# A change to a kernel

A Trainium2 kernel in raw Bass. Each change is traced through the code before it is run; then its result is given, and at the end why.

## The inputs

From the reference program:

~~~python
kernel_name = 'mk_decoder_preln_d1_seqx_r8_92eac3'
~~~

The reference program's inputs, by name, type and shape:

~~~text
x: float32 [16, 256, 128]
ctx_1024: float32 [16, 64, 128]
mask_BxSxS2_ik1: int32 [16, 256, 64]
L0_attn_W_q: float32 [128, 128]
L0_attn_W_k: float32 [128, 128]
L0_attn_W_v: float32 [128, 128]
L0_attn_W_out: float32 [128, 128]
L0_xattn_Wq: float32 [1024, 128]
L0_xattn_bq: float32 [1024]
L0_xattn_Wk: float32 [1024, 128]
L0_xattn_bk: float32 [1024]
L0_xattn_Wv: float32 [1024, 128]
L0_xattn_bv: float32 [1024]
L0_xattn_Wo: float32 [128, 1024]
L0_xattn_bo: float32 [128]
L0_ffn_w_router: float32 [8, 128]
L0_ffn_w1: float32 [8, 512, 128]
L0_ffn_b1: float32 [8, 512]
L0_ffn_w2: float32 [8, 128, 512]
L0_ffn_b2: float32 [8, 128]
~~~

## The kernel

This version passes the check below. Parts that the changes do not touch are left out, as marked.

~~~python
from contextlib import ExitStack
import concourse.bass as bass
import concourse.mybir as mybir
import numpy as np
F32, F32R, BF16 = mybir.dt.float32, mybir.dt.float32r, mybir.dt.bfloat16
I32, U32 = mybir.dt.int32, mybir.dt.uint32
ALU, ACT, AX = mybir.AluOpType, mybir.ActivationFunctionType, mybir.AxisListType
P = 128
NB, S, D = 16, 256, 128
ST = S // P
NH, DK = 16, 8
T2, DX = 64, 64
NX = 16
NPAIR = NX // 2
NE, FF = 8, 512
FB = FF // P
NPIECE = 3
ROWS = NPIECE * NPIECE * DK
EPS = 1e-5
# ... lines 20 to 36 stand in the diff
    def step(self, engine, stage, make, after=(), sem=None, add=1, apart=False):
        sem = sem or f"{engine}_{stage}"
        self.counts[sem] = self.counts.get(sem, 0) + add
        self.queues.setdefault(engine, []).append((list(after), make, sem, add, self.LEAD[stage], apart))
        return Done(sem, self.LEAD[stage], self.counts[sem])
    def dma(self, engine, stage, name, make, after=()):
        return self.step(engine, stage, make, after, f"dma_{name}", 16)
    def emit(self, eng, queue, sems, j, looped, spare=None):
        passed = {}
        for after, make, sem, add, lead, apart in queue:
            waits = 0
            for d in after:
                if d is None or (not looped and j + d.lead < 0):
                    continue
                k = self.per_batch[d.sem]
                count = k if d.count == END else d.count
                if passed.get((d.sem, d.lead), 0) >= count:
                    continue
                passed[d.sem, d.lead] = count
                eng.wait_ge(sems[d.sem], j * k + (d.lead * k + count))
                waits += 1
            if apart and looped and waits:
                eng.memset(spare, 0.0)
            make(eng, j + lead).then_inc(sems[sem], add)
def layer_norm(plan, stage, x, out, stats, moments, rstd, half, after, free):
# ... lines 62 to 69 left out
    def normalise(v, b):
        for n in range(ST):
            last = v.tensor_scalar(out[:, n, :], x[:, n, :], moments[:, n, 0:1], rstd[:, n:n + 1],
                                   ALU.subtract, ALU.mult)
        return last
    t = plan.step("vector", stage, statistics, after)
    t = plan.step("vector", stage, aggregate, [t], apart=True)
    t = plan.step("vector", stage, lambda v, b: v.tensor_scalar(
        rstd[:, :], moments[:, :, 1], EPS, None, ALU.add), [t])
    t = plan.step("gpsimd", stage, lambda g, b: g.tensor_tensor(
        rstd[:, :], rstd[:, :], half[:, :], ALU.pow), [t])
    return plan.step("vector", stage, normalise, [t, *free])
def transpose_tiles(plan, stage, dst, src, ident, after):
    def make(pe, b):
        for n in range(ST):
            last = pe.transpose(dst[:, n * P:(n + 1) * P], src[:, n, :], ident[:, :])
        return last
    return plan.step("tensor", stage, make, after)
def three_passes(pe, out, w_hi, w_lo, x_hi, x_lo, stop=True):
    pe.matmul(out, w_hi, x_hi, start=True, stop=False)
    pe.matmul(out, w_hi, x_lo, start=False, stop=False)
    return pe.matmul(out, w_lo, x_hi, start=False, stop=stop)
def f32(ap):
    return ap.bitcast(F32)
def build(nc, x, ctx_t, mask, attn_w, xq, xk, xv, xo, xbias, bo, w_router, w1, b1, w2, b2, out):
    stack = ExitStack()
    with stack:
# ... lines 97 to 102 left out
        a_all = dram("a_all", [NB, P, NX * T2], F32)
        u_all = dram("u_all", [NB, P, NPAIR * D], F32)
        r_all = dram("r_all", [NPIECE, NB, NX, T2], BF16)
        parts_dram = dram("parts_dram", [2, NPIECE, P, S], BF16)
        big = [psum(f"big{n}", [P, 2 * 512]) for n in range(3)]
        small = [psum(f"small{n}", [P, 512]) for n in range(2)]
        ident = sb("ident", [P, P])
# ... lines 110 to 112 left out
        iota8 = sb("iota8", [P, NE])
        iota_i = sb("iota_i", [P, NE], I32)
# ... lines 115 to 118 left out
        bo_all = sb("bo_all", [P, D])
        wr = sb("wr", [P, NE])
        w1_hi = sb("w1_hi", [P, NE, FF], F32R)
        w1_lo = sb("w1_lo", [P, NE, FF], F32R)
        w2_sb = sb("w2_sb", [P, NE, FB, D])
        b1_sb = sb("b1_sb", [P, NE * FB])
        b2_sb = sb("b2_sb", [NE, D])
        with ExitStack() as temporary:
            once(nc, temporary, sb, big, small, locals())
        main(nc, stack, sb, big, small, locals())
def once(nc, temporary, sb_, big, small, g):
    def sb(name, shape, dt=F32):
        return sb_(name, shape, dt, temporary)
    ident, w1_hi, w1_lo = g["ident"], g["w1_hi"], g["w1_lo"]
    wqk_raw = sb("wqk_raw", [P, 2, P])
    w1_raw = sb("w1_raw", [P, NE // 2, FF])
    ctx = sb("ctx", [P, NB * T2])
    xw = {n: sb(f"{n}_sb", [DX, NX, D]) for n in ("xq", "xk", "xv", "xo")}
    xb = sb("xb_sb", [DX, 3, NX])
    bv_cols = sb("bv_cols", [DX, NX, T2])
    bqk = sb("bqk", [DX, NX])
    ones_col = sb("ones_col", [DX, 1])
    gt = sb("gt", [P, NX, D])
    hh = sb("hh", [P, 2, NPAIR, D])
    vecs = sb("vecs", [P, 2, NX])
    beta = sb("beta", [NX, 1])
    u_bias = sb("u_bias", [P, NPAIR * D])
    r_f = sb("r_f", [NX, NB * T2])
    r_rest = sb("r_rest", [NX, NB * T2])
    r_parts = sb("r_parts", [NX, NPIECE, NB * T2], BF16)
    stage_buf = [sb(f"stage_buf{n}", [P, NB // 2, 1024]) for n in range(2)]
    plan = Plan()
    queues = plan.start()
    def load(name, dst, src, engine="sync"):
        return plan.dma(engine, "W", name, lambda e, b: e.dma_start(dst, src))
    W = lambda engine, make, after=(): plan.step(engine, "W", make, after)
# ... lines 155 to 164 left out
    load("rest", g["b1_sb"][:, :], g["b1"])
    load("rest", g["b2_sb"][:, :], g["b2"])
    got_w1 = load("w1", w1_raw[:, :, :], g["w1"][:, 0:NE // 2, :])
    got_rest = load("rest", g["w2_sb"][:, :, :, :], g["w2"])
    t = W("gpsimd", lambda e, b: e.memset(ident[:, :], 0.0))
    got_ident = W("gpsimd", lambda e, b: e.affine_select(
        out=ident[:, :], in_=ident[:, :], compare_op=ALU.not_equal, fill=1.0, base=0,
        pattern=[[-1, P]], channel_multiplier=1), [t])
    t = W("gpsimd", lambda e, b: e.iota(g["iota_i"][:, :], pattern=[[1, NE]], base=0, channel_multiplier=0))
# ... lines 174 to 179 left out
    turn = 0
    got_g = []
    for h0 in range(0, NX, 4):
        def fold(pe, b, h0=h0, dst=small[turn % 2]):
            for h in range(h0, h0 + 4):
                last = pe.matmul(dst[:, (h - h0) * D:(h - h0 + 1) * D], xw["xk"][:, h, :], xw["xq"][:, h, :],
                                 start=True, stop=True)
            return last
        t = W("tensor", fold, [got_xk, got_xq, small_free[turn % 2]])
# ... lines 189 to 209 left out
    for half in range(2):
        cols = slice(half * 512, half * 512 + 512)
# ... lines 212 to 223 left out
    for p in range(NPIECE):
        plan.dma("sync", "W", "r_out", lambda e, b, p=p: e.dma_start(
            g["r_all"][p].rearrange("b h t -> h b t"),
# ... lines 227 to 229 left out
    stored = [None, None]
    for half in range(2):
        buf = stage_buf[half]
        for h in range(0, NX, 2):
            def key_side(pe, b, h=h, half=half, dst=big[lot % 3]):
# ... lines 235 to 239 left out
            def keep(e, k, h=h, buf=buf, src=big[lot % 3]):
                to = buf[:, :, (h + k) * T2:(h + k + 1) * T2]
                of = src[:, k * 512:(k + 1) * 512].rearrange("p (b t) -> p b t", t=T2)
                return to, of, vecs[:, 0, h + k:h + k + 1]
            t1 = W("scalar", lambda a, b, keep=keep: a.activation(
                keep(a, 0)[0], keep(a, 0)[1], ACT.Identity, bias=keep(a, 0)[2]), [t, got_vecs])
            t2 = W("vector", lambda v, b, keep=keep: v.tensor_scalar(
                keep(v, 1)[0], keep(v, 1)[1], keep(v, 1)[2], None, ALU.add), [t, got_vecs, t1])
            big_free[lot % 3] = t2
            lot += 1
        stored[half] = plan.dma("sync", "W", f"a_out{half}", lambda e, b, half=half, buf=buf: e.dma_start(
            g["a_all"][half * NB // 2:(half + 1) * NB // 2].rearrange("b p n -> p b n"), buf[:, :, :]), [t1, t2])
    got_h = []
    for par in range(2):
        for q in range(0, NPAIR, 4):
            def fold_v(pe, b, par=par, q=q, dst=small[turn % 2]):
                for k in range(4):
                    h = 2 * (q + k) + par
                    last = pe.matmul(dst[:, k * D:(k + 1) * D], xw["xv"][:, h, :], xw["xo"][:, h, :],
                                     start=True, stop=True)
                return last
            t = W("tensor", fold_v, [got_xv, got_xo, small_free[turn % 2]])
            t = W("scalar", lambda a, b, par=par, q=q, src=small[turn % 2]: a.activation(
                hh[:, par, q:q + 4, :].rearrange("p q d -> p (q d)"), src[:, :], ACT.Copy), [t])
            small_free[turn % 2] = t
            got_h.append(t)
            turn += 1
    t = W("vector", lambda v, b: v.tensor_copy(
        bv_cols[:, :, :], xb[:, 2, :].unsqueeze(2).to_broadcast([DX, NX, T2])), [got_xb])
    def value_bias(pe, b, dst=big[lot % 3]):
        for h in range(NX):
            r0 = (h % 2) * T2
            last = pe.matmul(dst[r0:r0 + T2, (h // 2) * D:(h // 2 + 1) * D], bv_cols[:, h, :],
# ... lines 273 to 275 left out
    got_ub = W("vector", lambda v, b, src=big[lot % 3]: v.tensor_copy(u_bias[:, :], src[:, :]), [t])
    big_free[lot % 3] = got_ub
    lot += 1
    for b0 in range(NB):
        half, buf = b0 // (NB // 2), stage_buf[b0 // (NB // 2)]
        def value_side(pe, b, b0=b0, dst=big[lot % 3]):
            for k in range(2):
                for par in range(2):
                    last = pe.matmul(dst[par * T2:(par + 1) * T2, k * 512:(k + 1) * 512],
                                     ctx[:, b0 * T2:(b0 + 1) * T2],
# ... lines 286 to 289 left out
        t = W("vector", lambda v, b, b0=b0, buf=buf, src=big[lot % 3]: v.tensor_tensor(
            buf[:, b0 % (NB // 2), :], src[:, :], u_bias[:, :], ALU.add), [t, stored[half], got_ub])
        big_free[lot % 3] = t
        lot += 1
        if b0 % (NB // 2) == NB // 2 - 1:
            plan.dma("sync", "W", "u_out", lambda e, b, half=half, buf=buf: e.dma_start(
                g["u_all"][half * NB // 2:(half + 1) * NB // 2].rearrange("b p n -> p b n"), buf[:, :, :]), [t])
    def part(hi, lo, raw, after):
        t = W("gpsimd", lambda e, b: e.tensor_copy(hi, raw), after)
        return W("vector", lambda v, b: v.tensor_tensor(lo, raw, f32(hi), ALU.subtract), [t])
    part(g["wqk_hi"][:, :, :], g["wqk_lo"][:, :, :], wqk_raw[:, :, :], [got_wqk])
    for e0 in range(NE):
        if e0 == NE // 2:
            got_w1 = plan.dma("sync", "W", "w1_b", lambda e, b: e.dma_start(
                w1_raw[:, :, :], g["w1"][:, NE // 2:, :]), [t])
        t = part(w1_hi[:, e0, :], w1_lo[:, e0, :], w1_raw[:, e0 % (NE // 2), :], [got_w1])
    plan.finish()
    sems = {n: nc.alloc_semaphore(n + "_w") for n in plan.counts}
    with nc.Block() as block:
        for name in ("sync", "gpsimd", "vector", "scalar", "tensor"):
            def body(eng, name=name):
                plan.emit(eng, queues.get(name, []), sems, 0, False)
                if name == "sync":
                    for s in ("dma_r_out", "dma_a_out0", "dma_a_out1", "dma_u_out", "dma_rest"):
                        eng.wait_ge(sems[s], plan.per_batch[s])
# ... lines 315 to 317 left out
def main(nc, stack, sb, big, small, g):
    ident, minus_half = g["ident"], g["minus_half"]
    x_in = sb("x_in", [P, ST, D])
    x_keep = sb("x_keep", [P, ST, D])
    xn = sb("xn", [P, ST, D])
    stats_a, moments_a, rstd_a = sb("stats_a", [P, ST, 6]), sb("moments_a", [P, ST, 2]), sb("rstd_a", [P, ST])
    xt, xt_hi, xt_lo = sb("xt", [P, S]), sb("xt_hi", [P, S], F32R), sb("xt_lo", [P, S], F32R)
    parts = sb("parts", [P, NPIECE, 2, S], BF16)
    rest = sb("rest", [P, 2 * S])
    v_cols = sb("v_cols", [P, ST, NH, 32])
    q_stack = sb("q_stack", [P, NH, S], BF16)
    k_stack = sb("k_stack", [P, NH, S], BF16)
    max_a = sb("max_a", [P, ST, NH])
    max_parts = sb("max_parts", [NH, NPIECE, S], BF16)
    max_rest = sb("max_rest", [NH, S])
    NPROB = 3
    probs = [sb(f"probs{n}", [P, 4, S]) for n in range(NPROB)]
    o_cols = sb("o_cols", [P, 4, S])
    rec_a = sb("rec_a", [P, ST, NH])
    attn = sb("attn", [P, ST, NH, DK])
    attn_t = sb("attn_t", [P, S])
    x2, x2_bo, xn2, x2t = sb("x2", [P, ST, D]), sb("x2_bo", [P, ST, D]), sb("xn2", [P, ST, D]), sb("x2t", [P, S])
    stats_b, moments_b, rstd_b = sb("stats_b", [P, ST, 6]), sb("moments_b", [P, ST, 2]), sb("rstd_b", [P, ST])
    a_b, u_b = sb("a_b", [P, NX * T2]), sb("u_b", [P, NPAIR, D])
    r_b = sb("r_b", [NPIECE, NX * T2], BF16)
    mask_i = sb("mask_i", [P, ST, T2], I32)
    mask_neg = sb("mask_neg", [P, ST, T2])
    any_b = sb("any_b", [P, ST])
    s_b = sb("s_b", [P, ST, NX, T2])
    max_b, rec_b = sb("max_b", [P, ST, NX]), sb("rec_b", [P, ST, NX])
    p_t = sb("p_t", [P, NPAIR, S])
    x3, xn3, x3t = sb("x3", [P, ST, D]), sb("xn3", [P, ST, D]), sb("x3t", [P, S])
    x3_hi, x3_lo = sb("x3_hi", [P, S], F32R), sb("x3_lo", [P, S], F32R)
    logits, top_v = sb("logits", [P, ST, NE]), sb("top_v", [P, ST, NE])
    top_i, top_if = sb("top_i", [P, ST, NE], U32), sb("top_if", [P, ST, 2])
    gate = sb("gate", [P, 4, ST])
    cw2 = sb("cw2", [P, 2, ST, NE])
    cw = sb("cw", [P, ST, NE])
    cw_t = sb("cw_t", [NE, S])
    acc = sb("acc", [P, ST, D])
    hidden = [sb(f"hidden{n}", [P, FB, S]) for n in range(2)]
    plan = Plan()
    def iteration(has):
        plan.start()
        on_small = [0, [None, None]]
        if "B" in has or "C" in has:
            on_small[1] = [Done("vector_B", 0, END)] * 2
        def take_small():
            n = on_small[0] % 2
            on_small[0] += 1
            return n, small[n], on_small[1][n]
        def free_small(n, done):
            on_small[1][n] = done
        last_of = {}
        big2 = {"free": None}
        def stage_a():
            A = lambda engine, make, after=(): plan.step(engine, "A", make, after)
# ... lines 375 to 383 stand in the diff
            t_hi = A("vector", lambda v, b: v.tensor_copy(xt_hi[:, :], xt[:, :]), [t_xt])
# ... lines 385 to 391 stand in the diff
                    last = three_passes(pe, ps_qk[:, c * S:(c + 1) * S], g["wqk_hi"][:, c, :], g["wqk_lo"][:, c, :],
                                        xt_hi[:, :], xt_lo[:, :])
                return last
            t_qk = A("tensor", project, [t_lo, free])
            t = A("vector", lambda v, b: v.tensor_copy(
                parts[:, 0, :, :].rearrange("p c s -> p (c s)"), ps_qk[:, :]), [t_qk])
            t = A("vector", lambda v, b: v.tensor_tensor(
                rest[:, :], ps_qk[:, :], parts[:, 0, :, :].rearrange("p c s -> p (c s)"), ALU.subtract), [t])
            free_small(n, t)
            t = A("vector", lambda v, b: v.tensor_copy(
                parts[:, 1, :, :].rearrange("p c s -> p (c s)"), rest[:, :]), [t])
            t = A("vector", lambda v, b: v.tensor_tensor(
                parts[:, 2, :, :].rearrange("p c s -> p (c s)"), rest[:, :],
                parts[:, 1, :, :].rearrange("p c s -> p (c s)"), ALU.subtract), [t])
            for c in range(2):
                t_w = plan.dma("sync", "A", "parts_out", lambda e, b, c=c: e.dma_start(
                    g["parts_dram"][c].rearrange("k p s -> p k s"), parts[:, :, c, :]), [t])
            for a in range(NPIECE):
                t_st = plan.dma("sync", "A", "stacks", lambda e, b, a=a: e.dma_start(
                    q_stack[a * 24:(a + 1) * 24, :, :],
                    g["parts_dram"][0].rearrange("k (d h) s -> (k d) h s", d=DK)), [t_w, prev("tensor")])
                for k in range(NPIECE):
                    t_st = plan.dma("sync", "A", "stacks", lambda e, b, a=a, k=k: e.dma_start(
                        k_stack[a * 24 + k * 8:a * 24 + k * 8 + 8, :, :],
                        g["parts_dram"][1, a].rearrange("(d h) s -> d h s", d=DK)), [t_w, prev("tensor")])
            n, ps_v, free = take_small()
            def values(pe, b):
                for m in range(ST):
                    last = pe.matmul(ps_v[:, m * P:(m + 1) * P], xt[:, m * P:(m + 1) * P], g["wv_wo"][:, 0, :],
                                     start=True, stop=True)
                return last
            t = A("tensor", values, [t_xt, free])
            t_v = A("scalar", lambda a, b: a.activation(
# ... lines 425 to 431 stand in the diff
                        for h in range(h0, h0 + 4):
                            last = pe.matmul(big[2][:, (h - h0) * S:(h - h0 + 1) * S],
                                             q_stack[0:ROWS, h, m * P:(m + 1) * P], k_stack[0:ROWS, h, :],
                                             start=True, stop=True)
                        return last
                    t = A("tensor", scores, [t_st, big2["free"]])
# ... lines 438 to 444 stand in the diff
                    last = pe.transpose(ps_m[0:NH, m * P:(m + 1) * P], max_a[:, m, :], ident[:, :])
                return last
            t = A("tensor", turn_max, [t_mx, free])
            t = A("vector", lambda v, b: v.tensor_scalar(
                max_parts[:, 0, :], ps_m[0:NH, 0:S], -1.0, None, ALU.mult), [t])
            t = A("vector", lambda v, b: v.scalar_tensor_tensor(
                max_rest[:, :], ps_m[0:NH, 0:S], -1.0, max_parts[:, 0, :], ALU.mult, ALU.subtract), [t])
            free_small(n, t)
            t = A("vector", lambda v, b: v.tensor_copy(max_parts[:, 1, :], max_rest[:, :]), [t])
            t = A("vector", lambda v, b: v.tensor_tensor(
                max_parts[:, 2, :], max_rest[:, :], max_parts[:, 1, :], ALU.subtract), [t])
# ... lines 456 to 464 stand in the diff
            def by_key(u):
                h0, m = 4 * (u // ST), u % ST
                ps = big[u % 2]
                def make(pe, b):
                    for h in range(h0, h0 + 4):
                        last = pe.matmul(ps[:, (h - h0) * S:(h - h0 + 1) * S],
                                         k_stack[0:ROWS + NPIECE, h, m * P:(m + 1) * P],
                                         q_stack[0:ROWS + NPIECE, h, :], start=True, stop=True)
                    return last
                t_s[u] = A("tensor", make, [t_m, big_free[u % 2]])
                t_exp[u] = A("scalar", lambda a, b: a.activation(
                    probs[u % NPROB][:, :, :].rearrange("p h s -> p (h s)"), ps[:, :], ACT.Exp, scale=SCALE_A),
                    [t_s[u], t_pv[u - NPROB] if u >= NPROB else None])
                big_free[u % 2] = t_exp[u]
            def times_v(u):
                h0, m = 4 * (u // ST), u % ST
                def make(pe, b):
                    for h in range(h0, h0 + 4):
                        j = h - h0
                        last = pe.matmul(big[2][32 * j:32 * j + 32, (h0 // 4) * S:(h0 // 4 + 1) * S],
                                         v_cols[:, m, h, :], probs[u % NPROB][:, j, :],
                                         start=(m == 0), stop=(m == ST - 1))
                    return last
                t_pv[u] = A("tensor", make, [t_exp[u], t_v])
            by_key(0)
            by_key(1)
            for u in range(8):
# ... lines 492 to 513 stand in the diff
                    for q in range(4):
                        last = pe.transpose(ps[:, q * P:(q + 1) * P], o_cols[:, q, m * P:(m + 1) * P], ident[:, :])
                    return last
                t1 = B("tensor", turn, [t, free])
                cols = ps[:, :].rearrange("p (h w) -> p h w", w=32)
                t2 = B("vector", lambda v, b, m=m, cols=cols: v.reciprocal(rec_a[:, m, :], cols[:, :, DK]), [t1])
                t_at = B("vector", lambda v, b, m=m, cols=cols: v.tensor_tensor(
# ... lines 521 to 533 stand in the diff
                    last = pe.matmul(ps2[:, m * P:(m + 1) * P], attn_t[:, m * P:(m + 1) * P], g["wv_wo"][:, 1, :],
                                     start=True, stop=True)
                return last
# ... lines 537 to 558 stand in the diff
                    for k in range(2):
                        cols = slice(k * 512, (k + 1) * 512)
                        pe.matmul(big[2][:, cols], x2t[:, m * P:(m + 1) * P], a_b[:, cols], start=True, stop=False)
# ... lines 562 to 568 stand in the diff
                t = B("vector", lambda v, b, m=m: v.tensor_reduce(
                    max_b[:, m, :], s_b[:, m, :, :], AX.X, ALU.max), [t])
# ... lines 571 to 577 stand in the diff
                    s_b[:, m, :, :], s_b[:, m, :, :], ACT.Exp, scale=SCALE_B), [t_sub[m]])
                t = B("vector", lambda v, b, m=m: v.tensor_reduce(
                    rec_b[:, m, :], s_b[:, m, :, :], AX.X, ALU.add), [t])
                t = B("vector", lambda v, b, m=m: v.reciprocal(rec_b[:, m, :], rec_b[:, m, :]), [t])
                t = B("vector", lambda v, b, m=m: v.tensor_scalar(
                    rec_b[:, m, :], rec_b[:, m, :], any_b[:, m:m + 1], None, ALU.mult), [t, t_any])
# ... lines 584 to 590 stand in the diff
                    n, ps, free = take_small()
                    def turn(pe, b, ps=ps, m=m, q0=q0):
                        for q in range(4):
                            last = pe.transpose(
                                ps[:, q * P:(q + 1) * P],
                                s_b[:, m, 2 * (q0 + q):2 * (q0 + q) + 2, :].rearrange("p h t -> p (h t)"), ident[:, :])
                        return last
                    t = B("tensor", turn, [t_p[m], free])
                    to = p_t[:, q0:q0 + 4, m * P:(m + 1) * P]
                    src = ps[:, :].rearrange("p (q s) -> p q s", q=4)
# ... lines 601 to 607 stand in the diff
                    for q in range(NPAIR):
# ... lines 609 to 636 stand in the diff
                for m in range(ST):
                    last = v.max(top_v[:, m, :], logits[:, m, :])
                return last
            def places(v, b):
# ... lines 641 to 656 stand in the diff
                    for m in range(ST):
# ... lines 658 to 708 stand in the diff
                    for m in range(ST):
                        for f in range(FB):
                            last = pe.matmul(ps[:, m * P:(m + 1) * P], hidden[e0 % 2][:, f, m * P:(m + 1) * P],
# ... lines 712 to 749 stand in the diff
    ready = nc.alloc_semaphore("constants")
    with nc.Block() as block:
        def run(name):
            def body(eng):
                if name == "vector":
                    eng.memset(k_stack[64:96, :, :], 1.0).then_inc(ready, 1)
                    eng.memset(v_cols[:, :, :, :], 0.0).then_inc(ready, 1)
                    eng.wait_ge(ready, 2)
                    eng.memset(v_cols[:, :, :, DK:DK + 1], 1.0).then_inc(ready, 1)
                eng.wait_ge(ready, 3)
                for j, queues in segments:
                    queue = queues.get(name, [])
                    if not queue:
# ... lines 763 to 768 left out
                if name == "gpsimd":
                    eng.wait_ge(sems["dma_out"], NB * plan.per_batch["dma_out"])
# ... lines 771 to 776 left out
def kernel(x, ctx_1024, mask_BxSxS2_ik1, L0_attn_W_q, L0_attn_W_k, L0_attn_W_v, L0_attn_W_out, L0_xattn_Wq,
# ... lines 778 to 781 left out
    A = np.asarray
    by_head = lambda w: A(w).reshape(NX, DX, D).transpose(1, 0, 2)
    turned = lambda w: A(w).reshape(NH, DK, D).transpose(2, 1, 0).reshape(D, P)
    arrays = {
        "x": A(x),
        "ctx_t": A(ctx_1024).reshape(NB * T2, D).T,
        "mask": A(mask_BxSxS2_ik1),
# ... lines 789 to 792 left out
        "xo": A(L0_xattn_Wo).reshape(D, NX, DX).transpose(2, 1, 0),
# ... lines 794 to 797 left out
        "b1": A(L0_ffn_b1).reshape(NE * FB, P).T,
        "w2": A(L0_ffn_w2).reshape(NE, D, FB, P).transpose(3, 0, 2, 1),
# ... lines 800 to 805 left out
    out = nc.dram_tensor("out", (NB, S, D), F32, kind="ExternalOutput").ap()
    build(nc, *aps.values(), out)
    r = run_bass_kernel_spmd(nc, [arrays], core_ids=[0])
    return r.results[0]["out"]
~~~

## The check

Each version is built for the chip and then run in the instruction-level simulator with its race detector on. The run must end, and the outputs must be finite and agree with the reference within bounds. A version can fail by a data race, a semaphore race, a deadlock, NaN or inf, wrong values, a read of memory that it has not written, or a refusal by the build. The simulator fills memory that was never written with NaN and refuses most reads of bytes that still belong to an earlier tile.

## Change 1, to the kernel above

~~~diff
--- before.py
+++ after.py
@@ -20,17 +20,31 @@
 MASKED = -1e20
 SCALE_A, SCALE_B = DK ** -0.5, DX ** -0.5
 END = "end"
+ORDER = [x.split(":") for x in (
+    "A:norm B:sums C:up0 B:normalise C:route C:up1 A:turn B:turn C:down0 A:qkv C:up2 B:project "
+    "C:down1 C:up3 B:turn x2 C:down2 B:scores0 C:up4 A:max0 C:down3 B:scores1 A:max1 C:up5 A:max2 C:down4 "
+    "A:max3 A:max4 C:up6 A:max5 C:down5 A:max6 C:up7 A:max7 C:down6 A:turn max B:exp C:down7 C:end "
+    "A:values0 B:turn p0 A:values1 B:turn p1 A:values2 A:values3 B:times u A:values4 A:values5 "
+    "A:values6 B:turn x3 A:values7 A:end B:end").replace("turn x", "turn_x").replace("turn m", "turn_m")
+    .replace("turn p", "turn_p").replace("times u", "times_u").split()]
+ORDER = [(stage, until.replace("_", " ")) for stage, until in ORDER]
 class Done:
     def __init__(self, sem, lead, count):
         self.sem, self.lead, self.count = sem, lead, count
 class Plan:
     LEAD = {"A": 2, "B": 1, "C": 0, "W": 0}
     def __init__(self):
-        self.per_batch = {}
+        self.per_batch, self.points = {}, {}
         self.start()
     def start(self):
         self.counts, self.queues = {}, {}
         return self.queues
+    def name(self, point, done):
+        self.points[point] = done
+        return done
+    def before(self, point):
+        d = self.points.get(point)
+        return d and Done(d.sem, d.lead - 1, d.count)
     def finish(self):
         for sem, n in self.counts.items():
             assert self.per_batch.setdefault(sem, n) == n, sem
@@ -375,9 +389,11 @@
             before = lambda d: Done(d.sem, d.lead - 1, d.count)
             prev = lambda engine: Done(f"{engine}_A", 1, END)
             got_x = plan.dma("sync", "A", "x", lambda e, b: e.dma_start(
-                x_in[:, :, :], g["x"][b].rearrange("(n p) d -> p n d", p=P)), [prev("vector"), prev("scalar")])
+                x_in[:, :, :], g["x"][b].rearrange("(n p) d -> p n d", p=P)),
+                [plan.before("x normalised"), plan.before("x kept")])
             t_n = layer_norm(plan, "A", x_in, xn, stats_a, moments_a, rstd_a, minus_half, [got_x], [])
-            yield
+            plan.name("x normalised", t_n)
+            yield "norm"
             n, ps_t, free = take_small()
             t = transpose_tiles(plan, "A", ps_t, xn, ident, [t_n, free])
             t_xt = A("scalar", lambda a, b: a.activation(xt[:, :], ps_t[:, 0:S], ACT.Copy), [t])
@@ -385,7 +401,7 @@
             t_lo = A("vector", lambda v, b: v.tensor_tensor(xt_lo[:, :], xt[:, :], f32(xt_hi[:, :]),
                                                            ALU.subtract), [t_hi])
             free_small(n, t_xt)
-            yield
+            yield "turn"
             n, ps_qk, free = take_small()
             def project(pe, b):
                 for c in range(2):
@@ -425,7 +441,7 @@
                 v_cols[:, :, :, 0:DK], ps_v[:, 0:ST * P].rearrange("p (m h d) -> p m h d", m=ST, h=NH),
                 ACT.Copy), [t, prev("tensor")])
             free_small(n, t_v)
-            yield
+            yield "qkv"
             for m in range(ST):
                 for h0 in range(0, NH, 4):
                     def scores(pe, b, m=m, h0=h0):
@@ -438,7 +454,10 @@
                     t_mx = big2["free"] = A("vector", lambda v, b, m=m, h0=h0: v.tensor_reduce(
                         max_a[:, m, h0:h0 + 4], big[2][:, :].rearrange("p (h t) -> p h t", h=4),
                         AX.X, ALU.max), [t])
-                    yield
+                    if (m, h0) == (0, 0):
+                        plan.name("x kept", A("scalar", lambda a, b: a.activation(
+                            x_keep[:, :, :], x_in[:, :, :], ACT.Copy), [got_x, last_of.get("x2")]))
+                    yield f"max{m * 4 + h0 // 4}"
             n, ps_m, free = take_small()
             def turn_max(pe, b):
                 for m in range(ST):
@@ -456,9 +475,7 @@
             for k in range(NPIECE):
                 t_m = plan.dma("sync", "A", "max_rows", lambda e, b, k=k: e.dma_start(
                     q_stack[ROWS + k:ROWS + k + 1, :, :], max_parts[:, k, :]), [t])
-            A("scalar", lambda a, b: a.activation(x_keep[:, :, :], x_in[:, :, :], ACT.Copy),
-              [got_x, last_of.get("x2")])
-            yield
+            yield "turn max"
             t_exp, t_s = [None] * 8, [None] * 8
             t_pv = [None] * 8
             big_free = [None, None]
@@ -492,22 +509,22 @@
                 times_v(u)
                 if u + 2 < 8:
                     by_key(u + 2)
-                yield
+                yield f"values{u}"
         def stage_b():
             B = lambda engine, make, after=(): plan.step(engine, "B", make, after)
             prev = lambda engine: Done(f"{engine}_B", 0, END)
-            free = [prev("tensor"), prev("vector")]
-            plan.dma("sync", "B", "b_in", lambda e, b: e.dma_start(a_b[:, :], g["a_all"][b]), free)
-            plan.dma("sync", "B", "b_in", lambda e, b: e.dma_start(
-                u_b[:, :, :], g["u_all"][b].rearrange("p (q d) -> p q d", d=D)), free)
-            plan.dma("sync", "B", "b_in", lambda e, b: e.dma_start(
-                r_b[:, :].rearrange("k (h t) -> k h t", t=T2), g["r_all"][:, b]), free)
-            got_b = plan.dma("sync", "B", "b_in", lambda e, b: e.dma_start(
-                mask_i[:, :, :], g["mask"][b].rearrange("(n p) t -> p n t", p=P)), free)
+            got_a = plan.dma("sync", "B", "a_in", lambda e, b: e.dma_start(a_b[:, :], g["a_all"][b]),
+                             [plan.before("scores")])
+            got_r = plan.dma("sync", "B", "r_in", lambda e, b: e.dma_start(
+                r_b[:, :].rearrange("k (h t) -> k h t", t=T2), g["r_all"][:, b]), [plan.before("scores")])
+            got_mask = plan.dma("sync", "B", "mask_in", lambda e, b: e.dma_start(
+                mask_i[:, :, :], g["mask"][b].rearrange("(n p) t -> p n t", p=P)), [plan.before("mask")])
+            got_u = plan.dma("sync", "B", "u_in", lambda e, b: e.dma_start(
+                u_b[:, :, :], g["u_all"][b].rearrange("p (q d) -> p q d", d=D)), [plan.before("times u")])
             t = B("scalar", lambda a, b: a.activation(
                 o_cols[:, :, :].rearrange("p q s -> p (q s)"), big[2][:, :], ACT.Copy), [Done("tensor_A", 1, END)])
             big2["free"] = t
-            yield
+            yield "sums"
             for m in range(ST):
                 n, ps, free = take_small()
                 def turn(pe, b, ps=ps, m=m):
@@ -521,13 +538,13 @@
                     attn[:, m, :, :], cols[:, :, 0:DK], rec_a[:, m, :].unsqueeze(2).to_broadcast([P, NH, DK]),
                     ALU.mult), [t2])
                 free_small(n, t_at)
-            yield
+            yield "normalise"
             n, ps1, free = take_small()
             t = transpose_tiles(plan, "B", ps1, attn[:, :, :, :].rearrange("p m h d -> p m (h d)"), ident,
                                 [t_at, free])
             t = B("scalar", lambda a, b: a.activation(attn_t[:, :], ps1[:, 0:S], ACT.Copy), [t])
             free_small(n, t)
-            yield
+            yield "turn"
             n, ps2, free = take_small()
             def project(pe, b):
                 for m in range(ST):
@@ -537,22 +554,23 @@
             t = B("tensor", project, [t, free])
             t = last_of["x2"] = B("vector", lambda v, b: v.tensor_tensor(
                 x2[:, :, :], ps2[:, 0:S].rearrange("p (m d) -> p m d", m=ST), x_keep[:, :, :], ALU.add),
-                [t, Done("scalar_A", 1, END)])
+                [t, plan.before("x kept")])
             free_small(n, t)
             t_bo = B("gpsimd", lambda e, b: e.tensor_tensor(
                 x2_bo[:, :, :], x2[:, :, :], g["bo_all"][:, :].unsqueeze(1).to_broadcast([P, ST, D]), ALU.add), [t])
             t_n = layer_norm(plan, "B", x2, xn2, stats_b, moments_b, rstd_b, minus_half, [t], [])
             t_mk = B("vector", lambda v, b: v.tensor_scalar(
-                mask_neg[:, :, :], mask_i[:, :, :], 0.0, MASKED / SCALE_B, ALU.is_equal, ALU.mult), [got_b])
+                mask_neg[:, :, :], mask_i[:, :, :], 0.0, MASKED / SCALE_B, ALU.is_equal, ALU.mult), [got_mask])
+            plan.name("mask", t_mk)
             t = B("vector", lambda v, b: v.tensor_reduce(any_b[:, :], mask_neg[:, :, :], AX.X, ALU.max), [t_mk])
             t_any = B("vector", lambda v, b: v.tensor_scalar(
                 any_b[:, :], any_b[:, :], 0.0, None, ALU.is_equal), [t])
-            yield
+            yield "project"
             n, ps3, free = take_small()
             t = transpose_tiles(plan, "B", ps3, xn2, ident, [t_n, free])
             t_xt = B("scalar", lambda a, b: a.activation(x2t[:, :], ps3[:, 0:S], ACT.Copy), [t])
             free_small(n, t_xt)
-            yield
+            yield "turn x2"
             t_sub = [None] * ST
             for m in range(ST):
                 def scores(pe, b, m=m):
@@ -562,7 +580,8 @@
                         last = pe.matmul(big[2][:, cols], g["ones_row"][:, :], r_b[:, cols],
                                          start=False, stop=True)
                     return last
-                t = B("tensor", scores, [t_xt, got_b, big2["free"]])
+                t = B("tensor", scores, [t_xt, got_a, got_r, big2["free"]])
+                plan.name("scores", t)
                 t = big2["free"] = B("vector", lambda v, b, m=m: v.tensor_tensor(
                     s_b[:, m, :, :], big[2][:, :].rearrange("p (h t) -> p h t", h=NX),
                     mask_neg[:, m, :].unsqueeze(1).to_broadcast([P, NX, T2]), ALU.add), [t, t_mk])
@@ -571,7 +590,7 @@
                 t_sub[m] = B("gpsimd", lambda e, b, m=m: e.tensor_tensor(
                     s_b[:, m, :, :], s_b[:, m, :, :], max_b[:, m, :].unsqueeze(2).to_broadcast([P, NX, T2]),
                     ALU.subtract), [t])
-                yield
+                yield f"scores{m}"
             t_p = [None] * ST
             for m in range(ST):
                 t = B("scalar", lambda a, b, m=m: a.activation(
@@ -584,7 +603,7 @@
                 t_p[m] = B("vector", lambda v, b, m=m: v.tensor_tensor(
                     s_b[:, m, :, :], s_b[:, m, :, :], rec_b[:, m, :].unsqueeze(2).to_broadcast([P, NX, T2]),
                     ALU.mult), [t])
-            yield
+            yield "exp"
             t_pt = []
             for m in range(ST):
                 for q0 in range(0, NPAIR, 4):
@@ -601,7 +620,7 @@
                     t = B("vector", lambda v, b, to=to, src=src: v.tensor_copy(to, src), [t])
                     free_small(n, t)
                     t_pt.append(t)
-                yield
+                yield f"turn p{m}"
             n, ps4, free = take_small()
             def times_u(pe, b):
                 for m in range(ST):
@@ -609,28 +628,53 @@
                         last = pe.matmul(ps4[:, m * P:(m + 1) * P], p_t[:, q, m * P:(m + 1) * P], u_b[:, q, :],
                                          start=(q == 0), stop=(q == NPAIR - 1))
                 return last
-            t = B("tensor", times_u, [*t_pt, got_b, free])
+            t = B("tensor", times_u, [*t_pt, got_u, free])
+            plan.name("times u", t)
             t_x3 = B("vector", lambda v, b: v.tensor_tensor(
-                x3[:, :, :], ps4[:, 0:S].rearrange("p (m d) -> p m d", m=ST), x2_bo[:, :, :], ALU.add), [t, t_bo])
+                x3[:, :, :], ps4[:, 0:S].rearrange("p (m d) -> p m d", m=ST), x2_bo[:, :, :], ALU.add),
+                [t, t_bo, last_of.get("x3 read")])
+            plan.name("x3", t_x3)
             free_small(n, t_x3)
             t_n = layer_norm(plan, "B", x3, xn3, stats_b, moments_b, rstd_b, minus_half, [t_x3], [])
-            yield
+            yield "times u"
             n, ps5, free = take_small()
             t = transpose_tiles(plan, "B", ps5, xn3, ident, [t_n, free])
-            t_xt = B("scalar", lambda a, b: a.activation(x3t[:, :], ps5[:, 0:S], ACT.Copy), [t])
+            t_xt = plan.name("x3t", B("scalar", lambda a, b: a.activation(x3t[:, :], ps5[:, 0:S], ACT.Copy),
+                                      [t, last_of.get("routed")]))
             free_small(n, t_xt)
             t = B("vector", lambda v, b: v.tensor_copy(x3_hi[:, :], x3t[:, :]), [t_xt, last_of.get("up")])
-            B("vector", lambda v, b: v.tensor_tensor(
-                x3_lo[:, :], x3t[:, :], f32(x3_hi[:, :]), ALU.subtract), [t])
-            yield
+            plan.name("x3 parts", B("vector", lambda v, b: v.tensor_tensor(
+                x3_lo[:, :], x3t[:, :], f32(x3_hi[:, :]), ALU.subtract), [t]))
+            yield "turn x3"
+        def stage_c():
+            C = lambda engine, make, after=(): plan.step(engine, "C", make, after)
+            parts_3, got_x3t, got_x3 = plan.before("x3 parts"), plan.before("x3t"), plan.before("x3")
+            t_up, t_gelu, t_down = {}, {}, {}
+            def up(e0):
+                ps = big[e0 % 2]
+                def make(pe, b):
+                    for f in range(FB):
+                        cols = slice(f * P, (f + 1) * P)
+                        last = three_passes(pe, ps[:, f * S:(f + 1) * S], g["w1_hi"][:, e0, cols],
+                                            g["w1_lo"][:, e0, cols], x3_hi[:, :], x3_lo[:, :])
+                    return last
+                t_up[e0] = last_of["up"] = C("tensor", make, [parts_3, t_gelu.get(e0 - 2)])
+                def gelu(a, b):
+                    for f in range(FB):
+                        last = a.activation(hidden[e0 % 2][:, f, :], ps[:, f * S:(f + 1) * S], ACT.Gelu,
+                                            bias=g["b1_sb"][:, e0 * FB + f:e0 * FB + f + 1])
+                    return last
+                t_gelu[e0] = C("scalar", gelu, [t_up[e0], t_down.get(e0 - 2)])
+            up(0)
+            yield "up0"
             n, ps6, free = take_small()
             def route(pe, b):
                 for m in range(ST):
                     last = pe.matmul(ps6[:, m * NE:(m + 1) * NE], x3t[:, m * P:(m + 1) * P], g["wr"][:, :],
                                      start=True, stop=True)
                 return last
-            t = B("tensor", route, [t_xt, free])
-            t = B("vector", lambda v, b: v.tensor_copy(
+            t = last_of["routed"] = C("tensor", route, [got_x3t, free])
+            t = C("vector", lambda v, b: v.tensor_copy(
                 logits[:, :, :].rearrange("p m e -> p (m e)"), ps6[:, 0:ST * NE]), [t])
             free_small(n, t)
             def largest(v, b):
@@ -641,16 +685,16 @@
                 for m in range(ST):
                     last = v.max_index(top_i[:, m, :], top_v[:, m, :], logits[:, m, :])
                 return last
-            t = plan.step("vector", "B", largest, [t], apart=True)
-            t_i = plan.step("vector", "B", places, [t], apart=True)
-            t = B("vector", lambda v, b: v.tensor_tensor(
+            t = plan.step("vector", "C", largest, [t], apart=True)
+            t_i = plan.step("vector", "C", places, [t], apart=True)
+            t = C("vector", lambda v, b: v.tensor_tensor(
                 gate[:, 0, :], top_v[:, :, 1], top_v[:, :, 0], ALU.subtract), [t])
-            t_e = B("gpsimd", lambda e, b: e.tensor_tensor(
+            t_e = C("gpsimd", lambda e, b: e.tensor_tensor(
                 gate[:, 1, :], g["euler"][:, :], gate[:, 0, :], ALU.pow), [t])
-            t_if = B("vector", lambda v, b: v.tensor_copy(top_if[:, :, :], top_i[:, :, 0:2]), [t_i])
-            t = B("vector", lambda v, b: v.tensor_scalar(gate[:, 2, :], gate[:, 1, :], 1.0, None, ALU.add), [t_e])
-            t = B("vector", lambda v, b: v.reciprocal(gate[:, 2, :], gate[:, 2, :]), [t])
-            t = B("vector", lambda v, b: v.tensor_tensor(
+            t_if = C("vector", lambda v, b: v.tensor_copy(top_if[:, :, :], top_i[:, :, 0:2]), [t_i])
+            t = C("vector", lambda v, b: v.tensor_scalar(gate[:, 2, :], gate[:, 1, :], 1.0, None, ALU.add), [t_e])
+            t = C("vector", lambda v, b: v.reciprocal(gate[:, 2, :], gate[:, 2, :]), [t])
+            t = C("vector", lambda v, b: v.tensor_tensor(
                 gate[:, 3, :], gate[:, 1, :], gate[:, 2, :], ALU.mult), [t])
             def weigh(v, b):
                 for k in range(2):
@@ -658,51 +702,11 @@
                         last = v.tensor_scalar(cw2[:, k, m, :], g["iota8"][:, :], top_if[:, m, k:k + 1],
                                                gate[:, 2 + k, m:m + 1], ALU.is_equal, ALU.mult)
                 return last
-            t = B("vector", weigh, [t, t_if])
-            t_cw = B("vector", lambda v, b: v.tensor_tensor(
-                cw[:, :, :], cw2[:, 0, :, :], cw2[:, 1, :, :], ALU.add), [t, last_of.get("mix")])
-            yield
-            n, ps7, free = take_small()
-            def turn_cw(pe, b):
-                for m in range(ST):
-                    last = pe.transpose(ps7[0:NE, m * P:(m + 1) * P], cw[:, m, :], ident[:, :])
-                return last
-            t = B("tensor", turn_cw, [t_cw, free])
-            t = B("vector", lambda v, b: v.tensor_copy(cw_t[:, :], ps7[0:NE, 0:S]), [t])
-            free_small(n, t)
-            n, ps8, free = take_small()
-            def bias2(pe, b):
-                for m in range(ST):
-                    last = pe.matmul(ps8[:, m * P:(m + 1) * P], cw_t[:, m * P:(m + 1) * P], g["b2_sb"][:, :],
-                                     start=True, stop=True)
-                return last
-            t = B("tensor", bias2, [t, free])
-            t = B("vector", lambda v, b: v.tensor_tensor(
-                acc[:, :, :], ps8[:, 0:S].rearrange("p (m d) -> p m d", m=ST), x3[:, :, :], ALU.add),
-                [t, last_of.get("stored")])
-            free_small(n, t)
-            yield
-        def stage_c():
-            C = lambda engine, make, after=(): plan.step(engine, "C", make, after)
-            ready = Done("vector_B", 0, END)
-            t_up, t_gelu, t_down = {}, {}, {}
-            t_mix = [ready, ready]
-            def up(e0):
-                ps = big[e0 % 2]
-                def make(pe, b):
-                    for f in range(FB):
-                        cols = slice(f * P, (f + 1) * P)
-                        last = three_passes(pe, ps[:, f * S:(f + 1) * S], g["w1_hi"][:, e0, cols],
-                                            g["w1_lo"][:, e0, cols], g_x3_hi, g_x3_lo)
-                    return last
-                g_x3_hi, g_x3_lo = x3_hi[:, :], x3_lo[:, :]
-                t_up[e0] = last_of["up"] = C("tensor", make, [ready, t_gelu.get(e0 - 2)])
-                def gelu(a, b):
-                    for f in range(FB):
-                        last = a.activation(hidden[e0 % 2][:, f, :], ps[:, f * S:(f + 1) * S], ACT.Gelu,
-                                            bias=g["b1_sb"][:, e0 * FB + f:e0 * FB + f + 1])
-                    return last
-                t_gelu[e0] = C("scalar", gelu, [t_up[e0], t_down.get(e0 - 2)])
+            t = C("vector", weigh, [t, t_if])
+            t_cw = C("vector", lambda v, b: v.tensor_tensor(
+                cw[:, :, :], cw2[:, 0, :, :], cw2[:, 1, :, :], ALU.add), [t])
+            yield "route"
+            t_mix = [t_cw] * ST
             def down(e0):
                 n, ps, free = take_small()
                 def make(pe, b):
@@ -712,38 +716,56 @@
                                              g["w2_sb"][:, e0, f, :], start=(f == 0), stop=(f == FB - 1))
                     return last
                 t_down[e0] = C("tensor", make, [t_gelu[e0], free])
+                so_far = x3 if e0 == 0 else acc
                 for m in range(ST):
                     t_mix[m] = C("vector", lambda v, b, m=m: v.scalar_tensor_tensor(
-                        acc[:, m, :], ps[:, m * P:(m + 1) * P], cw[:, m, e0:e0 + 1], acc[:, m, :],
-                        ALU.mult, ALU.add), [t_down[e0], t_mix[m]])
-                last_of["mix"] = t_mix[ST - 1]
+                        acc[:, m, :], ps[:, m * P:(m + 1) * P], cw[:, m, e0:e0 + 1], so_far[:, m, :],
+                        ALU.mult, ALU.add), [t_down[e0], t_mix[m], got_x3, plan.before("stored") if e0 == 0 else None])
+                if e0 == 0:
+                    last_of["x3 read"] = t_mix[ST - 1]
                 free_small(n, t_mix[ST - 1])
-            up(0)
-            yield
             for e0 in range(NE):
                 if e0 + 1 < NE:
                     up(e0 + 1)
-                    yield
+                    yield f"up{e0 + 1}"
                 down(e0)
-                yield
-            last_of["stored"] = plan.dma("gpsimd", "C", "out", lambda e, b: e.dma_start(
-                g["out"][b].rearrange("(n p) d -> p n d", p=P), acc[:, :, :]), t_mix)
-            yield
-        order = ("B A C A B C B C A B C C B C B"
-                 " C B C C B C A"
-                 " A C A C A C A C A C A C A C C A"
-                 " B A B A A B A B A A B A B A A B A").split()
+                if e0 == 3:
+                    n, ps7, free = take_small()
+                    def turn_cw(pe, b):
+                        for m in range(ST):
+                            last = pe.transpose(ps7[0:NE, m * P:(m + 1) * P], cw[:, m, :], ident[:, :])
+                        return last
+                    t = C("tensor", turn_cw, [t_cw, free])
+                    t_cwt = C("vector", lambda v, b: v.tensor_copy(cw_t[:, :], ps7[0:NE, 0:S]), [t])
+                    free_small(n, t_cwt)
+                if e0 == 4:
+                    n, ps8, free = take_small()
+                    def bias2(pe, b):
+                        for m in range(ST):
+                            last = pe.matmul(ps8[:, m * P:(m + 1) * P], cw_t[:, m * P:(m + 1) * P],
+                                             g["b2_sb"][:, :], start=True, stop=True)
+                        return last
+                    t = C("tensor", bias2, [t_cwt, free])
+                    t_mix = [C("vector", lambda v, b: v.tensor_tensor(
+                        acc[:, :, :], ps8[:, 0:S].rearrange("p (m d) -> p m d", m=ST), acc[:, :, :], ALU.add),
+                        [t, *t_mix])] * ST
+                    free_small(n, t_mix[0])
+                yield f"down{e0}"
+            plan.name("stored", plan.dma("gpsimd", "C", "out", lambda e, b: e.dma_start(
+                g["out"][b].rearrange("(n p) d -> p n d", p=P), acc[:, :, :]), t_mix))
+        order = ORDER
         running = {"A": stage_a(), "B": stage_b(), "C": stage_c()}
-        for s in order:
-            if s in has:
-                next(running[s], None)
-        for s in "CBA":
-            if s in has:
-                for _ in running[s]:
-                    pass
+        for stage, until in order:
+            if stage in has:
+                for label in running[stage]:
+                    if label == until:
+                        break
+        for stage in has:
+            assert next(running[stage], None) is None, stage
         queues = plan.queues
         plan.finish()
         return queues
+    iteration("ABC")
     segments = [(-2, iteration("A")), (-1, iteration("AB")), ("loop", iteration("ABC")),
                 (NB - 2, iteration("BC")), (NB - 1, iteration("C"))]
     sems = {n: nc.alloc_semaphore(n) for n in plan.per_batch}
~~~

### Trace

1. The hunks in order.
- `ORDER`, `Plan.name`, `Plan.before`: labelled schedule; a named point read one batch back (`lead - 1`).
- A: load of `x_in` waits on "x normalised" and "x kept"; the `x_keep` copy moves to after the first `max` group.
- B: `b_in` splits into `a_in`, `r_in`, `mask_in`, `u_in`; `x2` waits on "x kept"; `x3` waits on "x3 read"; `x3t` waits on "routed".
- Route, gates, `turn_cw`, `bias2` move from B to C; `down(0)` reads `x3`, writes `acc`; `ready` is removed.
- Driver loop runs to labels; one extra `iteration("ABC")` fills `points`.

2. Do the labels parse? After the replaces and `replace("_", " ")` the labels are "turn x2", "turn max", "turn p0", "turn p1", "times u", "turn x3", equal to the yields. Breaking from `for label in running[stage]` leaves the generator alive. "C:end", "A:end", "B:end" match nothing and exhaust the generators, so the assert holds. C yields up0, route, up1, down0, up2 … up7, down6, down7, as in `ORDER`.

3. Are the named counts stable? `points` are filled by the dry iteration; counts are per stage semaphore. `apart` adds no count. Each stage issues the same steps in every segment, so `per_batch` agrees. `before` gives A points lead 1, B points lead 0, C points lead −1. At j = −2, lead 1 is skipped; at j = −1, lead 0 is skipped. "stored" at lead −1 in the loop: `j*16 + (−16 + 16)` = 0 at j = 0, a wait that passes at once; at j = 5 it is 80, the five stores of batches 0–4. Correct value.

4. `x_in`. Readers: the layer norm on vector, last `normalise` ("x normalised"), and the `x_keep` copy ("x kept"). The load waits on both, one batch back. Closed.

5. `x_keep`. Written in A:max0, with `last_of.get("x2")` from B:project, which is earlier in `ORDER`. Read by `x2` of the next iteration behind `plan.before("x kept")`: B at lead 1 of j+1 is batch j+2, the batch A kept at j. Both directions have a wait.

6. B loads. `a_b`, `r_b`: `plan.name("scores", t)` is overwritten per m, so the point is the m = 1 matmul group, the last reader; matmuls complete in order per the Trainium skill, "TensorE: Matmul & The Clock Gate". `mask_i` has the single reader `t_mk`. `u_b` is read only by `times_u`. Each load has its own semaphore, 16 per batch, and the next load is behind its consumer, so no two increments can fill one wait.

7. PSUM `small`, takes in order for ABC: normalise 0,1; route 0; A turn 1; B turn 0; down0 1; qkv 0,1; project 0; down1 1; turn x2 0; down2 1; down3 0, turn_cw 1; down4 0, bias2 1; down5 0; turn max 1 comes after down6: down5 0, down6 1, turn max 0, down7 1; turn p 0,1,0,1; times u 0; turn x3 1. Every take is freed before the next take of that slot, by the last reader. Across iterations the first takes wait on `Done("vector_B", 0, END)`, the `x3_lo` step, which follows `x3_hi`, which waits on the scalar `x3t` copy of slot 1; slot 0's reader `t_x3` precedes it in the data chain. In the final "C" segment the same wait covers route and down0. Closed.

8. `big[0]`, `big[1]`. C's `up(0)` lost `ready` and waits on `parts_3`. Does that cover A's last `Exp` reads of the previous iteration? `times_v(6)`, `times_v(7)` wait on `t_exp[6]`, `t_exp[7]` and sit earlier on the tensor queue than `up(0)`, `up(1)`. In the other direction, `by_key(0)`, `by_key(1)` start with `big_free` None, but they come after down6 and down7 on the tensor queue, which waited on `t_gelu[6]`, `t_gelu[7]`. The waits on the same queue carry both.

9. `big[2]`. The "sums" copy waits on `tensor_A` END; B scores0, A max0, B scores1, A max1–7 chain through `big2["free"]`. `times_v(0)` follows `turn_max`, which waited on the last `t_mx`. Ordered throughout.

10. `x3t`, `x3`, `x3_hi/lo`. Route reads `x3t` behind `got_x3t`; the next write waits on "routed", set at C:route before B:turn x3. `x3` is read by `down(0)` behind `got_x3`; the rewrite waits on "x3 read", m = 1, count after m = 0 on the same semaphore. `x3_hi` waits on `last_of["up"]` = up7, and `x3_lo` follows it. In the "AB" segment these are None, and no C has run yet.

11. `acc`. First write is `down(0)` from `x3`, so nothing unwritten is read; it waits on the previous store. At e0 = 4 the bias add waits on both `t_mix`, and down5 waits on it. Value: x3 + Σ cw·down + cw·b2, the same sum reordered. The store waits on both final `t_mix`.

12. `cw`, `cw_t`, gates. The write of `cw` lost `last_of["mix"]`. Earlier readers: mixes of down0–7 and `turn_cw` of the previous batch. Chain: `t_cw` ← … ← logits copy ← route ← `got_x3t` ← `turn x3` ← `times_u` ← `t_pt` copy of "turn p0" q0 = 4, whose transposes took slot 1 with `free` = down7's `t_mix[1]`. That is a semaphore chain from the last mix. `turn_cw` precedes route on the tensor queue, whose completion is awaited. In the last segment, C of batch 15 follows segment "BC", where "turn p" again takes down7's slot within two takes. `cw_t` is rewritten after a later tensor step than the old `bias2`. `gate[:,1]` on gpsimd and `top_*`, `cw2` lie behind the same chain.

13. `hidden`. gelu 0 and 1 have no `t_down`; `up(0)` completes after the previous down6/down7 on the in-order tensor queue. Closed by `t_up[e0]`.

14. Deadlock? All in-iteration waits refer to steps already issued in the global order; `before` points refer to the previous iteration. On sync, the head waits ("x normalised", "x kept", "scores", "mask", "times u") are previous-iteration events needing no later DMA. The store on gpsimd is issued at C:end and nothing it waits on lies behind it. One same-iteration use: none of the `before` calls target the current batch.

15. Build. `scalar_tensor_tensor` has one PSUM input, `x3` in SBUF at partition 0; the bias add likewise. No new buffers; three more semaphores. The loop emission lines are left out.

16. Weighing. No fault was found. The riskiest new access is the write of `cw`, ordered through the chain closed by `t = B("tensor", turn, [t_p[m], free])` and `got_x3t`; next is `up(0)` onto `big[0]`, closed by `[t_exp[u], t_v]`. A residual race among these indirect orders is possible; the forecast is a pass.

Verdict before the run: it passes the check (chance of passing: 71 in 100).

### Result

The version passed the check.

## Why change 1 passed

A near version failed with a data race:

~~~text
RaceCondition: Single-core race (core 0)
READ(x_keep) without proper synchronization with prior op WRITE(x_keep) which is Activation instruction #36, but this READ is only synchronized with Activation instructions through #34.
Prior Instruction I-1608 : ACT Activation wait:S[dma_x]>=32 out=[dt.float32@x_keep_set:[[256, 128], [1, 256]]] in=[dt.float32@x_in_set:[[256, 128], [1, 256]], 0, 1, 0] func=ActivationFunctionType.Copy  update:S[scalar_A]++1
Current Instruction I-854 : DVE TensorTensor wait:S[scalar_A]>=3 out=[dt.float32@x2_set:[[256, 128], [1, 256]]] in=[dt.float32@small0_set:[[512, 128], [1, 256]], dt.float32@x_keep_set:[[256, 128], [1, 256]]] op=AluOpType.add  update:S[vector_B]++1
~~~

From that version to this one:

~~~diff
--- before.py
+++ after.py
@@ -442,6 +442,4 @@
                 ACT.Copy), [t, prev("tensor")])
             free_small(n, t_v)
-            plan.name("x kept", A("scalar", lambda a, b: a.activation(
-                x_keep[:, :, :], x_in[:, :, :], ACT.Copy), [got_x, last_of.get("x2")]))
             yield "qkv"
             for m in range(ST):
@@ -457,4 +455,7 @@
                         max_a[:, m, h0:h0 + 4], big[2][:, :].rearrange("p (h t) -> p h t", h=4),
                         AX.X, ALU.max), [t])
+                    if (m, h0) == (0, 0):
+                        plan.name("x kept", A("scalar", lambda a, b: a.activation(
+                            x_keep[:, :, :], x_in[:, :, :], ACT.Copy), [got_x, last_of.get("x2")]))
                     yield f"max{m * 4 + h0 // 4}"
             n, ps_m, free = take_small()
~~~

The weakest place is `x_keep`, one buffer that the scalar engine refills for the next batch while the vector step `x2` must still read the current one. The copy's only direct guard against that read is `last_of.get("x2")`. By the code, `last_of` starts empty in each `iteration`, is filled in `ORDER` sequence, and `emit` drops a wait that is None. The Trainium skill, "Trainium Architecture — The Big Picture", states that engines are ordered only by semaphores.

`ORDER` runs "A:qkv", then "B:project", then "A:max0". Under `if (m, h0) == (0, 0):` the copy is issued after `last_of["x2"]` is set, so it waits for the read. It also lies behind the `x2t` copy of "B:turn x2" on the scalar queue, and that copy waits on transposes that follow `x2`.

The near version issued the copy before `yield "qkv"`, where the entry was still None. The message shows this. I-1608 carries `wait:S[dma_x]>=32`, the second load, batch 1. I-854 carries `wait:S[scalar_A]>=3`, the third scalar step of batch 0 (`xt`, `v_cols`, `x_keep`), its own copy. So `x2` of batch 0 was ordered after its own copy, but nothing held back batch 1's copy (#36 against #34). On a chip that could add the wrong batch's residual (not run).

The trace in hindsight. Step 5 decided it: "from B:project, which is earlier in `ORDER`" is the guard the near version lacked. Step 16 ranked `cw` and `big[0]` above it.

Step 7 slips once: "turn max 1" is wrong; the slot is 0, as the step itself then says.

Step 14 is false: "none of the `before` calls target the current batch". Four target the caller's own batch, produced one iteration earlier: "x kept" in B; "x3 parts", "x3t", "x3" in C.

Step 15 is false: "three more semaphores". It is four: `b_in` becomes four names, and `gpsimd_C` is new.

Step 4 rested on the left-out statistics lines, steps 3 and 15 on the left-out loop emission. The run settles the doubt about the indirect orders of steps 8, 12 and 13 for the simulator only.

To carry over. When a step moves in a hand-written issue order and waits through a lookup such as `last_of.get(...)` that may return None, check that the step which fills the entry is issued earlier in the same iteration; otherwise the wait that protects the previous reader vanishes silently.
